# A change to a kernel

A Trainium2 kernel in raw Bass. Each change is traced through the code before it is run; then its result is given, and at the end why.

## The inputs

From the reference program:

~~~python
kernel_name = 'mk_gps_d1_gnn_r8_dd3b99'
~~~

The reference program's inputs, by name, type and shape:

~~~text
x: float32 [2500, 256]
src: int32 [42500]
dst: int32 [42500]
L0_gnn_W0: float32 [512, 256]
L0_gnn_b0: float32 [256]
L0_gnn_W1: float32 [512, 256]
L0_gnn_b1: float32 [256]
L0_gnn_W2: float32 [512, 256]
L0_gnn_b2: float32 [256]
L0_gnn_Wf: float32 [1024, 256]
L0_gnn_bf: float32 [256]
L0_mix_Wqkv: float32 [256, 768]
L0_mix_Wout: float32 [256, 256]
L0_mix_gamma: float32 [256]
L0_ffn_U_i: float32 [256, 256]
L0_ffn_V_i: float32 [256, 256]
L0_ffn_b_i: float32 [256]
L0_ffn_U_f: float32 [256, 256]
L0_ffn_V_f: float32 [256, 256]
L0_ffn_b_f: float32 [256]
L0_ffn_U_c: float32 [256, 256]
L0_ffn_V_c: float32 [256, 256]
L0_ffn_b_c: float32 [256]
L0_ffn_U_o: float32 [256, 256]
L0_ffn_V_o: float32 [256, 256]
L0_ffn_b_o: float32 [256]
~~~

## The kernel

This version passes the check below. Parts that the changes do not touch are left out, as marked.

~~~python
import concourse.bass as bass
from concourse import mybir
from contextlib import ExitStack
F32 = mybir.dt.float32
FP16 = mybir.dt.float16
I32 = mybir.dt.int32
U32 = mybir.dt.uint32
ALU = mybir.AluOpType
ACT = mybir.ActivationFunctionType
AX = mybir.AxisListType
ds = bass.ds
def graph_layer_kernel(nc, x, src, dst, W0, b0, W1, b1, W2, b2, Wf, bf, Wqkv, Wout, gamma,
                       U_i, V_i, b_i, U_f, V_f, b_f, U_c, V_c, b_c, U_o, V_o, b_o, out):
    P = nc.NUM_PARTITIONS
    N, D = x.shape
    E = src.shape[0]
    KH = D // P
    NT = -(-N // P)
    NP = NT * P
    LAST = N - (NT - 1) * P
    HEADS, DH = 8, 32
    SCALE = DH ** -0.5
    EPS = 1e-5
    LAYERS = 3
    G, GR = 4, 32
    UG, SU = 6, 3
    BG = UG * SU
    NG = BG * (-(-N // (BG * G)))
    NU = NG // UG
    ND = NG * G
    US = NT * G
    ET = -(-E // P)
    EL = E - (ET - 1) * P
    ER = (E - P) // GR + 2
    EB = -(-ER // P)
    NGP = -(-NG // 64) * 64
    HG = NGP // 2
    CW = 512
    CHUNKS = [(c, min(CW, ND - c)) for c in range(0, ND, CW)]
    CH, L, UN = 32, 80, 8
    USED = -(-N // L)
    WARM = 3
    SKIP = UN
    COARSE = 7 * UN
    TOL = 2.0 ** -15
    TC = 4
    GW = KH * CH
    assert CH * L == NP and (NT - 2) % 3 == 0
    y_dram = nc.dram_tensor("y_dram", (NP, 2 * D), FP16, kind="Internal").ap()
    ctx = ExitStack()
    with ctx:
        def sb(name, shape, dt):
            return ctx.enter_context(nc.sbuf_tensor(name, shape, dt))
        def sem(name):
            return ctx.enter_context(nc.semaphore(name))
        ps = [ctx.enter_context(nc.psum_tensor(f"bank{i}", [P, 512], F32)) for i in range(8)]
        X = sb("X", [P, NT, D], F32)
        hT = sb("hT", [P, KH, NP], F32)
        AT = sb("AT", [P, NT, ND], FP16)
        Yp = sb("Yp", [P, NT, 2, D], FP16)
        rz = sb("rz", [P, ND + ND // 2], F32)
        inv = rz[:, 0:ND]
# ... lines 63 to 65 left out
        tmp = sb("tmp", [P, KH, CW], F32)
        ident = sb("ident", [P, P], F32)
        ones_h = sb("ones_h", [P, P], FP16)
        ones_f = sb("ones_f", [P, P], F32)
# ... lines 70 to 75 left out
        flag = sb("flag", [1, 4], I32)
# ... lines 77 to 79 left out
        gen_iota = sb("gen_iota", [P, CW], I32)
        gen_src = sb("gen_src", [P, 1], U32)
        gen_dst = sb("gen_dst", [P, 1], I32)
        gen_col = sb("gen_col", [P, 1], F32)
        norms = sb("norms", [P, 3], F32)
        bound = sb("bound", [P, 3], F32)
        scale = sb("scale", [P, LAYERS, 2], I32)
        scale_f = scale[:, :, :].bitcast(F32)
        expo = sb("expo", [P, 1], I32)
        degree = sb("degree", [1, 4, 8], F32)
        at32 = AT[:, :, :].rearrange("p a b -> p (a b)").bitcast(F32)
        yp32 = Yp[:, :, :, :].rearrange("p a b c -> p (a b c)").bitcast(F32)
        cut = [0]
        def early(n):
            cut[0] += n
            return at32[:, cut[0] - n:cut[0]]
        wqkv = early(KH * 3 * D).rearrange("p (k n) -> p k n", k=KH)
        wout = early(KH * D).rearrange("p (k n) -> p k n", k=KH)
        gam = early(D)
# ... lines 99 to 117 left out
        def build(n32):
            cut2[0] += n32
            assert cut2[0] <= ND + ND // 2
            return rz[:, cut2[0] - n32:cut2[0]]
        onehot_u = build(2 * BG * US // 2).bitcast(FP16).rearrange("p (b g n) -> p b g n", b=2, g=BG)
        onehot_a = build(2 * BG * P // 2).bitcast(FP16).rearrange("p (b g n) -> p b g n", b=2, g=BG)
# ... lines 124 to 130 left out
        inside = sb("inside", [P, NGP], FP16)
# ... lines 132 to 165 left out
        h_hi = st[:, 12 * GW:13 * GW].bitcast(FP16).rearrange("p (b n) -> p b n", b=2)
        h_lo = st[:, 13 * GW:14 * GW].bitcast(FP16).rearrange("p (b n) -> p b n", b=2)
        names = """x_last_loaded wmix_loaded mixvec_loaded edges_loaded bias_loaded
        const_ready iota_ready x_bn x_stat var_done std_done rstd_done xn_ready xt_done xt_copied
        kv_done k_copied kmax_done kmaxb_ready kshift_done kexp_done v_copied v_ones ctx_done
        ctx_den ctx_norm ctx_tr ctx_trc ctxw_done ctxw_copied
        q_done qmax_done qsub_done qexp_done qsum_done qrec_done qn_done qt_done qt_copied
        att_done att_copied att_bn att_stats att_std att_rstd att_n att_added bf_added
        raw_set dve_step first_ready less_done starts_sum start_lo start_ready row_hot edge_fields fields_done
        inside_ready pair_ready hot_ready counts_done counts_stored
        cnt_done inv_a inv_done some_done
        wd_done y_done y_hi y_lo cat_added agg_done u_done t1_done t2_done t3_done h_done
        mean2_done norm_ready norm_sum scale_ready
        std2_done rstd2_done x2_bn x2_stat xn2_ready xt2_done xt2_copied
        u_loaded v_loaded gb_loaded g_done g_stored g_wrap v_hi v_lo st_init
        cg_done ci_done co_done gg_done gi_done go_done hc_done c_done tc_done hhi_done h_f32
        hlo_done end_diff end_total end_max end_tr end_flag shift_c noted
        gen_cols gen_hots gen_used y_stored gen_iota_ready graph_flag
        scan_done ht_done y_added out_stored warm_done""".split()
        S = {n: sem(n) for n in names}
# ... lines 186 to 191 left out
        XT = -(-(NT - 1) // (LAYERS + 1))
        ST, FT = 8, 12
        block = ctx.enter_context(nc.Block())
        def col(t):
            return slice(t * P, (t + 1) * P)
        NC = len(CHUNKS)
        def degree_bank(c):
            return ps[(4 + c) % 8]
        def edge_tiles(eng, body):
            body(0, P, True, False)
            with eng.Fori(1, ET - 1) as t:
                body(t, P, False, False)
            body(ET - 1, EL, False, True)
# ... lines 205 to 228 left out
        TW = TC * L
        def gate_input_order(transpose, gates):
            t = 0
            for s in range(-1, NP // TW):
                while t < min(NT, -(-(s + 2) * TW // P)):
                    transpose(t)
                    t += 1
                if s >= 0:
                    gates(s)
# ... lines 238 to 340 left out
                def body(t, rows, first, last):
                    n = p * ET + t
                    pool.wait_ge(S["gen_used"], n + 1)
                    if rows == P:
                        s_, d_ = src[ds(t * P, P)], dst[ds(t * P, P)]
                    else:
                        s_, d_ = src[(ET - 1) * P:E], dst[(ET - 1) * P:E]
                    pool.dma_start(gen_src[0:rows, :], s_.bitcast(U32).rearrange("(p o) -> p o", o=1)) \
                        .then_inc(S["gen_edges", p // NC], 16)
                    pool.dma_start(gen_dst[0:rows, :], d_.rearrange("(p o) -> p o", o=1)) \
                        .then_inc(S["gen_edges", p // NC], 16)
                    if gather:
                        pool.wait_ge(S["gen_edges", p // NC], (t + (p % NC * ET + 1)) * 32)
                        pool.sem_inc(S["noted"], 1)
                        nc.gpsimd.indirect_dma_start(
                            out=gen_rows[0:rows, :], out_offset=None, in_=y_dram[:, :],
                            in_offset=bass.IndirectOffsetOnAxis(ap=gen_src[0:rows, 0:1], axis=0)) \
                            .then_inc(S["gen_gathered", p // NC], 16)
# ... lines 359 to 374 left out
            def transposed_copies(done, copied, dest):
                for t in range(NT):
                    act.wait_ge(S[done], t + 1)
                    nc.scalar.copy(dest[:, :, col(t)], ps[t % 2][:, 0:D].rearrange("p (k n) -> p k n", k=KH)) \
                        .then_inc(S[copied], 1)
# ... lines 380 to 414 left out
            def first_parts(l):
                act.wait_ge(S["scale_ready"], l + 1)
                for t in range(NT):
                    n = l * NT + t
                    act.wait_ge(S["y_done"], n + 1)
                    nc.scalar.activation(Yp[:, t, 0, :], ps[t % 2][:, 0:D], ACT.Identity,
                                         scale=scale_f[:, l, 0:1]).then_inc(S["y_hi"], 1)
# ... lines 422 to 440 left out
            def copy_transposed(t):
                act.wait_ge(S["xt2_done"], t + 1)
                nc.scalar.copy(hT[:, :, col(t)], ps[4 + t % 2][:, 0:D].rearrange("p (k n) -> p k n", k=KH)) \
                    .then_inc(S["xt2_copied"], 1)
            def store_gates(s):
                for b in range(3 * KH):
                    n = s * 3 * KH + b
                    act.wait_ge(S["g_done"], n + 1)
                    dest = xg[:, 0:L, b * CH + TC * s:b * CH + TC * s + TC].rearrange("p t c -> p c t")
                    nc.scalar.activation(dest, ps[n % 4][:, 0:TW].rearrange("p (c t) -> p c t", c=TC),
                                         ACT.Identity, bias=gcol[:, b // KH, b % KH:b % KH + 1]) \
                        .then_inc(S["g_stored"], 1)
# ... lines 453 to 472 left out
        def _(dve):
# ... lines 474 to 477 left out
            nc.vector.memset(v1[:, :, :, P:P + 1], 1.0).then_inc(S["v_ones"], 1)
            def norm_stats(data, ready, done, stats):
                for t in range(NT):
                    ready(t)
                    if t >= 2:
                        dve.wait_ge(S[stats], t - 1)
                    nc.vector.bn_stats(bn6[:, t % 2, :], data[:, t, :]).then_inc(S[done], 1)
                    dve.wait_ge(S[done], t + 1)
                    nc.vector.bn_aggr(stat[:, t, :], bn6[:, t % 2, :]).then_inc(S[stats], 1)
                dve.wait_ge(S[stats], NT)
            def x_ready(t):
                if t % XT == 0 and t < NT - 1:
                    dve.wait_ge(S["x_loaded", t // XT], 16)
                if t == NT - 1:
                    dve.wait_ge(S["x_last_loaded"], 16)
            norm_stats(X, x_ready, "x_bn", "x_stat")
            nc.vector.tensor_scalar(mean[:, :], stat[:, :, 1], EPS, None, ALU.add).then_inc(S["var_done"], 1)
            dve.wait_ge(S["std_done"], 1)
            nc.vector.reciprocal(rstd[:, :], rstd[:, :]).then_inc(S["rstd_done"], 1)
            dve.wait_ge(S["rstd_done"], 1)
            for t in range(NT):
                if t >= 2:
                    dve.wait_ge(S["xt_done"], t - 1)
                nc.vector.tensor_scalar(xn[:, t % 2], X[:, t, :], stat[:, t, 0:1], rstd[:, t:t + 1],
                                        ALU.subtract, ALU.mult).then_inc(S["xn_ready"], 1)
            done = [0]
            log_p, log_g = P.bit_length() - 1, G.bit_length() - 1
            def step(ins):
                done[0] += 1
                ins.then_inc(S["dve_step"], 1)
                dve.wait_ge(S["dve_step"], done[0])
            def rows_below():
                dve.wait_ge(S["edges_loaded"], 96)
                nc.vector.tensor_copy(first[:, :], draw[:, :, 0]).then_inc(S["first_ready"], 1)
                dve.wait_ge(S["first_ready"], 1)
                dve.wait_ge(S["iota_ready"], 12)
                for b in range(EB):
                    nc.vector.tensor_scalar(less[:, b, :], begin[:, :], first[:, b:b + 1], None, ALU.is_gt) \
                        .then_inc(S["less_done"], 1)
            def source_fields():
                nc.vector.tensor_scalar(f_i, sraw, log_p, log_g, ALU.arith_shift_right, ALU.arith_shift_left) \
                    .then_inc(S["edge_fields"], 1)
                nc.vector.tensor_scalar(f_j, draw, G - 1, None, ALU.bitwise_and).then_inc(S["edge_fields"], 1)
                dve.wait_ge(S["edge_fields"], 2)
                nc.vector.tensor_tensor(f_i, f_i, f_j, ALU.bitwise_or).then_inc(S["edge_fields"], 1)
                dve.wait_ge(S["edge_fields"], 3)
                nc.vector.tensor_copy(edge_u, f_i).then_inc(S["edge_fields"], 1)
            def other_fields():
                nc.vector.tensor_scalar(sraw, sraw, P - 1, None, ALU.bitwise_and).then_inc(S["edge_fields"], 1)
                nc.vector.tensor_scalar(draw, draw, log_g, None, ALU.arith_shift_right).then_inc(S["edge_fields"], 1)
                dve.wait_ge(S["edge_fields"], 6)
                nc.vector.tensor_copy(edge_a, sraw).then_inc(S["edge_fields"], 1)
                nc.vector.tensor_copy(edge_g, draw).then_inc(S["edge_fields"], 1)
            def start_rows():
                dve.wait_ge(S["starts_sum"], 1)
                for h in range(2):
                    nc.vector.tensor_scalar(start[:, h * HG:(h + 1) * HG], ps[h][:, 0:HG], -1.0, 0.0,
                                            ALU.add, ALU.max).then_inc(S["start_ready"], 1)
                dve.wait_ge(S["start_ready"], 2)
                for b in range(EB):
                    nc.vector.tensor_scalar(less[:, b, :], start[:, :], row_no[:, b:b + 1], None, ALU.is_equal) \
                        .then_inc(S["row_hot"], 1)
            def window_pairs():
                dve.wait_ge(S["fields_done"], 3)
                for h in range(2):
                    g_ = slice(h * HG, (h + 1) * HG)
                    nc.vector.tensor_tensor(inside[:, g_], ps[6 + h][:, 0:HG], group[:, g_], ALU.is_equal) \
                        .then_inc(S["inside_ready"], 1)
                for h in range(2):
                    g_ = slice(h * HG, (h + 1) * HG)
                    nc.vector.tensor_copy(pair_u[:, g_, :], ps[h][:, 0:HG].unsqueeze(2).to_broadcast([P, HG, 2])) \
                        .then_inc(S["pair_ready"], 1)
                dve.wait_ge(S["inside_ready"], 2)
                for h in range(2):
                    g_ = slice(h * HG, (h + 1) * HG)
                    nc.vector.scalar_tensor_tensor(out=pair_a[:, g_, :],
                                                   in0=ps[4 + h][:, 0:HG].unsqueeze(2).to_broadcast([P, HG, 2]),
                                                   scalar=1.0,
                                                   in1=inside[:, g_].unsqueeze(2).to_broadcast([P, HG, 2]),
                                                   op0=ALU.add, op1=ALU.mult).then_inc(S["pair_ready"], 1)
            def weight_norms(l):
                dve.wait_ge(S["wd_loaded", l], 16)
                dve.wait_ge(S["wcat_loaded", l], 16)
                lower, d_ = Wcat[:, l % 2, :, 0:D], Wd[:, l % 2]
                nc.vector.tensor_tensor(d_, d_, lower, ALU.subtract).then_inc(S["wd_done"], 1)
                dve.wait_ge(S["wd_done"], l + 1)
                square = tmp[:, 0, 0:KH * D] if l == 0 else squares
                sq = square.rearrange("p (k n) -> p k n", k=KH)
                for i, w_ in enumerate((d_, lower)):
                    step(nc.vector.tensor_tensor(sq, w_, w_, ALU.mult))
                    step(nc.vector.tensor_reduce(norms[:, i:i + 1], sq, AX.XY, ALU.add))
                step(nc.vector.tensor_tensor(square[:, 0:KH], bcol[:, l, :], bcol[:, l, :], ALU.mult))
                nc.vector.tensor_reduce(norms[:, 2:3], square[:, 0:KH], AX.X, ALU.add) \
                    .then_inc(S["norm_ready"], 1)
            def set_scale(l):
                dve.wait_ge(S["norm_sum"], l + 1)
                total = ps[1][:, 0:3]
                step(nc.vector.tensor_tensor(bound[:, 1:2], bound[:, 0:1], total[:, 1:2], ALU.mult))
                step(nc.vector.tensor_scalar(expo[:, :], bound[:, 1:2].bitcast(I32), 23, None,
                                             ALU.arith_shift_right))
                step(nc.vector.tensor_scalar(expo[:, :], expo[:, :], -125.0, None, ALU.add))
                step(nc.vector.tensor_scalar(expo[:, :], expo[:, :], 1, None, ALU.arith_shift_right))
                step(nc.vector.tensor_scalar(expo[:, :], expo[:, :], -1.0, 15.0 + 127.0, ALU.mult, ALU.add))
                step(nc.vector.tensor_scalar(expo[:, :], expo[:, :], 127.0, None, ALU.min))
                step(nc.vector.tensor_scalar(scale[:, l, 0:1], expo[:, :], 23, None, ALU.arith_shift_left))
                step(nc.vector.tensor_scalar(expo[:, :], expo[:, :], -1.0, 254.0, ALU.mult, ALU.add))
                step(nc.vector.tensor_scalar(scale[:, l, 1:2], expo[:, :], 23, None, ALU.arith_shift_left))
                step(nc.vector.tensor_copy(norms[:, :], total))
                step(nc.vector.tensor_tensor(bound[:, 1:2], norms[:, 0:1], norms[:, 1:2], ALU.add))
                step(nc.vector.tensor_tensor(bound[:, 1:2], bound[:, 1:2], bound[:, 0:1], ALU.mult))
                step(nc.vector.tensor_scalar(bound[:, 1:2], bound[:, 1:2], 2.0, None, ALU.mult))
                step(nc.vector.tensor_tensor(bound[:, 0:1], bound[:, 1:2], norms[:, 2:3], ALU.add))
                step(nc.vector.tensor_scalar(bound[:, 0:1], bound[:, 0:1], 2.0, None, ALU.mult))
                nc.vector.tensor_scalar(bound[:, 0:1], bound[:, 0:1], 1.0, None, ALU.mult) \
                    .then_inc(S["scale_ready"], 1)
# ... lines 593 to 603 left out
                    other_fields()
                if t == ST + 2:
                    start_rows()
                if t == FT + 4:
                    window_pairs()
            dve.wait_ge(S["bias_loaded"], 48)
            step(nc.vector.memset(bound[:, :], float(D)))
            weight_norms(0)
            set_scale(0)
            dve.wait_ge(S["kmaxb_ready"], 1)
            for t in range(NT):
                rows = LAST if t == NT - 1 else P
                if t >= 2:
                    dve.wait_ge(S["kexp_done"], t - 1)
                nc.vector.tensor_tensor(kshift[0:rows, t % 2], kraw[0:rows, t, :], kmaxb[0:rows],
                                        ALU.subtract).then_inc(S["kshift_done"], 1)
            dve.wait_ge(S["ctx_done"], NT)
            dve.wait_ge(S["iota_ready"], 5)
            for k in range(KH):
                nc.vector.reciprocal(den[:, 2 * k:2 * k + 1], ps[2 + k][:, P:P + 1]).then_inc(S["ctx_den"], 1)
                dve.wait_ge(S["ctx_den"], 2 * k + 1)
                nc.vector.tensor_scalar(den[:, 2 * k + 1:2 * k + 2], den[:, 2 * k:2 * k + 1], SCALE, None,
                                        ALU.mult).then_inc(S["ctx_den"], 1)
                dve.wait_ge(S["ctx_den"], 2 * k + 2)
                nc.vector.scalar_tensor_tensor(out=ctxn[:, k, :], in0=ps[2 + k][:, 0:P],
                                               scalar=den[:, 2 * k + 1:2 * k + 2], in1=hmask,
                                               op0=ALU.mult, op1=ALU.mult).then_inc(S["ctx_norm"], 1)
            def heads(ap):
                return ap.rearrange("p (h c) -> p h c", c=DH)
            def spread(ap):
                return ap.unsqueeze(2).to_broadcast([P, HEADS, DH])
            for t in range(NT + 3):
# ... lines 636 to 650 left out
                if was:
                    dve.wait_ge(S["qsum_done"], t)
                    nc.vector.reciprocal(qmx[:, c, 2, :], qmx[:, c, 1, :]).then_inc(S["qrec_done"], 1)
                if t >= 3:
                    dve.wait_ge(S["att_copied"], t - 2)
# ... lines 656 to 658 left out
                if was:
# ... lines 660 to 662 left out
                    nc.vector.tensor_tensor(heads(qn[:, c]), heads(qs[:, c]), spread(qmx[:, c, 2, :]),
                                            ALU.mult).then_inc(S["qn_done"], 1)
                if t >= 3:
                    dve.wait_ge(S["att_bn"], t - 2)
# ... lines 667 to 669 left out
            dve.wait_ge(S["att_std"], 1)
            nc.vector.reciprocal(rstd[:, :], rstd[:, :]).then_inc(S["att_rstd"], 1)
            dve.wait_ge(S["att_rstd"], 1)
            dve.wait_ge(S["bf_added"], 1)
            def second_part(l, t):
                n = l * NT + t
                if l < LAYERS:
                    dve.wait_ge(S["y_hi"], n + 1)
                    nc.vector.scalar_tensor_tensor(out=Yp[:, t, 1, :], in0=ps[t % 2][:, 0:D],
                                                   scalar=scale_f[:, l, 0:1], in1=Yp[:, t, 0, :],
                                                   op0=ALU.mult, op1=ALU.subtract).then_inc(S["y_lo"], 1)
                else:
                    dve.wait_ge(S["y_done"], n + 1)
# ... lines 683 to 694 left out
            for t in range(NT + 1):
# ... lines 696 to 699 left out
                if t:
                    dve.wait_ge(S["att_n"], t)
                    nc.vector.scalar_tensor_tensor(out=X[:, t - 1, :], in0=att[:, t - 1, :],
                                                   scalar=rstd[:, t - 1:t], in1=X[:, t - 1, :],
                                                   op0=ALU.mult, op1=ALU.add).then_inc(S["att_added"], 1)
                    second_part(0, t - 1)
            def halves(ap, count):
                return ap.rearrange("p (n o) -> p n o", o=2).unsqueeze(1).to_broadcast([P, BG, count, 2])
            dve.wait_ge(S["pair_ready"], 4)
            for n in range(NG // BG):
                if n >= 2:
                    dve.wait_ge(S["counts_done"], (n - 1) * SU)
                g_ = slice(n * BG, (n + 1) * BG)
                for hot, iota, pair, w in ((onehot_u, iota_u, pair_u, US), (onehot_a, iota_a, pair_a, P)):
                    nc.vector.tensor_tensor(hot[:, n % 2].rearrange("p g (n o) -> p g n o", o=2),
                                            halves(iota[:, :], w // 2),
                                            pair[:, g_, :].unsqueeze(2).to_broadcast([P, BG, w // 2, 2]),
                                            ALU.is_equal).then_inc(S["hot_ready"], 1)
            def bounds(c, n):
                c0, w = CHUNKS[c]
                dve.wait_ge(S["cnt_done"], n)
                nc.vector.tensor_scalar(tmp[:, c % 2, 0:w], degree_bank(c)[:, 0:w], 1.0, None, ALU.max) \
                    .then_inc(S["inv_a"], 1)
                nc.vector.tensor_scalar(some[:, c0:c0 + w], degree_bank(c)[:, 0:w], 1.0, None, ALU.min) \
                    .then_inc(S["some_done"], 1)
            def inverse(c, n):
                c0, w = CHUNKS[c]
                dve.wait_ge(S["inv_a"], n)
                nc.vector.reciprocal(inv[:, c0:c0 + w], tmp[:, c % 2, 0:w]).then_inc(S["inv_done"], 1)
            for c, (c0, w) in enumerate(CHUNKS):
                bank = degree_bank(c)[0:1, 0:w]
                dve.wait_ge(S["cnt_done"], c + 1)
                for row, op in enumerate((ALU.add, ALU.max)):
                    nc.vector.tensor_reduce(degree[:, row, c:c + 1], bank, AX.X, op).then_inc(S["dve_step"], 1)
            done[0] += 2 * NC
            dve.wait_ge(S["dve_step"], done[0])
            step(nc.vector.tensor_reduce(degree[:, 2, 0:1], degree[:, 0, 0:NC], AX.X, ALU.add))
            step(nc.vector.tensor_reduce(degree[:, 2, 1:2], degree[:, 1, 0:NC], AX.X, ALU.max))
            step(nc.vector.tensor_scalar(degree[:, 2, 2:3], degree[:, 2, 0:1], float(E), None, ALU.is_equal))
            step(nc.vector.tensor_scalar(degree[:, 2, 3:4], degree[:, 2, 1:2], 2048.0, None, ALU.is_lt))
            nc.vector.tensor_tensor(flag[0:1, 1:2], degree[:, 2, 2:3], degree[:, 2, 3:4], ALU.mult) \
                .then_inc(S["graph_flag"], 1)
            for c in range(NC):
                bounds(c, c + 1)
                inverse(c, c + 1)
            def hot_rows(p):
                c0, w = CHUNKS[p % NC]
                def body(t, rows, first, last):
                    n = p * ET + t
                    dve.wait_ge(S["gen_edges", p // NC], (t + (p % NC * ET + 1)) * 32)
                    nc.vector.tensor_scalar(gen_col[0:rows, :], gen_dst[0:rows, :], -float(c0), None, ALU.add) \
                        .then_inc(S["gen_cols"], 1)
                    dve.wait_ge(S["gen_cols"], n + 1)
                    nc.vector.tensor_scalar(gen_hot[0:rows, 0:w], gen_iota[0:rows, 0:w], gen_col[0:rows, 0:1],
                                            None, ALU.is_equal).then_inc(S["gen_hots"], 1)
                edge_tiles(dve, body)
            for l in range(LAYERS + 1):
# ... lines 757 to 760 left out
                    break
                if l == 0:
                    dve.wait_ge(S["graph_flag"], 1)
                    exact = dve.value_load(flag[0:1, 1:2], min_val=0, max_val=1)
                    with dve.If(exact < 1):
                        dve.wait_ge(S["gen_iota_ready"], 1)
                        for c in range(NC):
                            hot_rows(c)
                            bounds(c, NC + c + 1)
                            inverse(c, NC + c + 1)
                        dve.wait_ge(S["inv_done"], 2 * NC)
                        dve.nop()
                    dve.nop()
                dve.wait_ge(S["inv_done"], len(CHUNKS))
                for c, (c0, w) in enumerate(CHUNKS):
                    m = l * len(CHUNKS) + c
                    with dve.If(exact < 1):
                        hot_rows(NC + m)
                        dve.nop()
                    dve.wait_ge(S["agg_done"], m + 1)
                    if c:
                        dve.wait_ge(S["h_done"], m * KH)
                    else:
                        dve.wait_ge(S["y_lo"], (l + 1) * NT)
                    for k in range(KH):
                        nc.vector.scalar_tensor_tensor(
                            out=tmp[:, k, 0:w], in0=ps[(2 if c % 2 == 0 else 6) + k][:, 0:w],
                            scalar=scale_f[:, l, 1:2], in1=inv[:, c0:c0 + w], op0=ALU.mult, op1=ALU.mult) \
                            .then_inc(S["t1_done"], 1)
                    dve.wait_ge(S["u_done"], m + 1)
                    for k in range(KH):
                        dve.wait_ge(S["t1_done"], m * KH + k + 1)
                        nc.vector.tensor_tensor(tmp[:, k, 0:w], tmp[:, k, 0:w], ps[4 + k][:, 0:w],
                                                ALU.add).then_inc(S["t2_done"], 1)
                    for k in range(KH):
                        dve.wait_ge(S["t2_done"], m * KH + k + 1)
                        nc.vector.scalar_tensor_tensor(out=tmp[:, k, 0:w], in0=tmp[:, k, 0:w],
                                                       scalar=bcol[:, l, k:k + 1], in1=some[:, c0:c0 + w],
                                                       op0=ALU.add, op1=ALU.mult).then_inc(S["t3_done"], 1)
                    if l + 1 < LAYERS and c == 1:
                        weight_norms(l + 1)
                    if l + 1 < LAYERS and c == 2:
                        set_scale(l + 1)
            dve.wait_ge(S["x2_stat"], NT)
            nc.vector.tensor_scalar(mean[:, :], stat[:, :, 1], EPS, None, ALU.add).then_inc(S["mean2_done"], 1)
            dve.wait_ge(S["std2_done"], 1)
            nc.vector.reciprocal(rstd[:, :], rstd[:, :]).then_inc(S["rstd2_done"], 1)
            dve.wait_ge(S["rstd2_done"], 1)
            for t in range(NT):
                if t >= 2:
                    dve.wait_ge(S["xt2_done"], t - 1)
                nc.vector.tensor_scalar(xn2[:, t % 2], X[:, t, :], stat[:, t, 0:1], rstd[:, t:t + 1],
                                        ALU.subtract, ALU.mult).then_inc(S["xn2_ready"], 1)
            dve.wait_ge(S["v_loaded"], 48)
            nc.vector.tensor_copy(Vhi, Vraw).then_inc(S["v_hi"], 1)
# ... lines 816 to 827 left out
            def kc(ap):
                return ap.rearrange("p (k c) -> p k c", k=KH)
            before = hist[:, :, 0:CH * L].rearrange("p k (c t) -> p k c t", t=L)
            behind = hist[:, :, 1:CH * L + 1].rearrange("p k (c t) -> p k c t", t=L)
            def steps(r, first, end, full):
                with dve.Fori(first // UN, end // UN) as j:
                    n = r * L + j * UN - SKIP
                    for u in range(UN):
# ... lines 836 to 842 left out
                        nc.vector.tensor_tensor_scan(pairs[:, new].rearrange("p n o -> p (n o)"),
                                                     factors.rearrange("p n o -> p (n o)"),
                                                     terms.rearrange("p n o -> p (n o)"),
                                                     0.0, ALU.mult, ALU.add).then_inc(S["c_done"], 1)
                        dve.wait_ge(S["tc_done"], n + (u + 1))
                        nc.vector.tensor_tensor(h_hi[:, new], go, tc, ALU.mult) \
# ... lines 849 to 854 left out
            def after(r, look):
# ... lines 856 to 858 left out
                if look is not None:
# ... lines 860 to 864 left out
                    nc.vector.tensor_reduce(moved[:, 0:1], diff[:, :, :, 1:USED], AX.XYZ, ALU.max,
                                            apply_absolute_value=True).then_inc(S["end_max"], 1)
                    dve.wait_ge(S["end_tr"], look)
                    nc.vector.tensor_reduce(warm[:, 0:1], ps[6][0:1, 0:P], AX.X, ALU.max) \
# ... lines 869 to 888 left out
        def _(pe):
            def transposes(ready, done, copied, src_):
                for t in range(NT):
                    pe.wait_ge(S[ready], t + 1)
                    if t >= 2:
                        pe.wait_ge(S[copied], t - 1)
                    for k in range(KH):
                        ins = nc.tensor.transpose(ps[t % 2][:, col(k)], src_[:, t % 2, col(k)], ident[:, :])
                    ins.then_inc(S[done], 1)
            pe.wait_ge(S["iota_ready"], 10)
            transposes("xn_ready", "xt_done", "xt_copied", xn)
            def node_product(bank, t, w, off=0):
                for k in range(KH):
                    ins = nc.tensor.matmul(bank[:, off:off + w.shape[2]], hT[:, k, col(t)], w[:, k, :],
                                           start=(k == 0), stop=(k == KH - 1))
                return ins
            def sum_norms(l):
                pe.wait_ge(S["norm_ready"], l + 1)
                nc.tensor.matmul(ps[1][:, 0:3], ones_f[:, :], norms[:, :], start=True, stop=True) \
                    .then_inc(S["norm_sum"], 1)
# ... lines 909 to 927 left out
                                ins = nc.tensor.matmul(ps[bank + h][:, 0:HG], f[:, b, :],
                                                       less[:, b, h * HG:(h + 1) * HG],
                                                       start=(b == 0), stop=(b == EB - 1))
                        ins.then_inc(S["fields_done"], 1)
            def q_product(t):
                if t >= 2:
                    pe.wait_ge(S["qsub_done"], t - 1)
                node_product(ps[t % 2], t, wqkv[:, :, 0:D]).then_inc(S["q_done"], 1)
            pe.wait_ge(S["pair_ready"], 4)
            sum_norms(0)
            q_product(0)
            pe.wait_ge(S["scale_ready"], 1)
            q_product(1)
            pe.wait_ge(S["v_copied"], NT)
            pe.wait_ge(S["v_ones"], 1)
            for t in range(NT):
                rows = LAST if t == NT - 1 else P
                pe.wait_ge(S["kexp_done"], t + 1)
                for k in range(KH):
                    ins = nc.tensor.matmul(ps[2 + k][:, 0:P + 1], kexp[0:rows, t % 2, col(k)],
                                           v1[0:rows, t, k, :], start=(t == 0), stop=(t == NT - 1))
# ... lines 949 to 978 left out
            def y_tiles(l):
                if l < LAYERS:
                    pe.wait_ge(S["wcat_loaded", l], 16)
                pe.wait_ge(S["wf_loaded", l], 16)
                if l < LAYERS:
                    pe.wait_ge(S["scale_ready"], l + 1)
                for t in range(NT):
                    n = l * NT + t
                    if l and t * P % CW == 0:
                        pe.wait_ge(S["h_done"], ((l - 1) * NC + t * P // CW + 1) * KH)
                    if n >= 2:
                        pe.wait_ge(S["cat_added"], n - 1)
                    if l < LAYERS:
                        ins = node_product(ps[t % 2], t, Wcat[:, l % 2, :, :])
                    else:
                        ins = node_product(ps[t % 2], t, Wcat[:, l % 2, :, D:2 * D], D)
                    ins.then_inc(S["y_done"], 1)
            pe.wait_ge(S["qsub_done"], NT)
            y_tiles(0)
            for n in range(NU):
                if n % SU == 0:
                    pe.wait_ge(S["hot_ready"], 2 * (n // SU + 1))
                if n >= 4:
                    pe.wait_ge(S["counts_stored"], n - 3)
                for i in range(UG):
                    g = n % SU * UG + i
                    ins = nc.tensor.matmul(ps[n % 4][:, i * US:(i + 1) * US], onehot_a[:, n // SU % 2, g, :],
                                           onehot_u[:, n // SU % 2, g, :], start=True, stop=True)
                ins.then_inc(S["counts_done"], 1)
            def degrees(c):
                c0, w = CHUNKS[c]
                for s in range(NT):
                    ins = nc.tensor.matmul(degree_bank(c)[:, 0:w], ones_h[:, :], AT[:, s, c0:c0 + w],
                                           start=(s == 0), stop=(s == NT - 1))
                ins.then_inc(S["cnt_done"], 1)
            def edge_products(p, outs):
                w = CHUNKS[p % NC][1]
                def body(t, rows, first, last):
                    n = p * ET + t
                    pe.wait_ge(S["gen_hots"], n + 1)
                    if p >= NC:
                        pe.wait_ge(S["gen_gathered", p // NC], (t + (p % NC * ET + 1)) * 16)
                    for i, (bank, lhs, begin, end) in enumerate(outs):
                        ins = nc.tensor.matmul(bank[:, 0:w], lhs[0:rows], gen_hot[0:rows, 0:w],
                                               start=first and begin, stop=last and end)
                    ins.then_inc(S["gen_used"], 1)
                edge_tiles(pe, body)
            pe.wait_ge(S["counts_stored"], NU)
            for c in range(NC):
                degrees(c)
            for l in range(LAYERS + 1):
                if l:
                    y_tiles(l)
                if l == LAYERS:
                    break
                if l == 0:
                    pe.wait_ge(S["graph_flag"], 1)
                    exact = pe.value_load(flag[0:1, 1:2], min_val=0, max_val=1)
                    with pe.If(exact < 1):
                        pe.sem_inc(S["gen_used"], 1)
                        pe.wait_ge(S["some_done"], NC)
                        for c in range(NC):
                            edge_products(c, [(degree_bank(c), ones_h, True, True)])
                            pe.drain().then_inc(S["cnt_done"], 1)
                        pe.wait_ge(S["some_done"], 2 * NC)
                        pe.drain()
                    pe.nop()
                pe.wait_ge(S["y_lo"], (l + 1) * NT)
                pe.wait_ge(S["wd_done"], l + 1)
                for c, (c0, w) in enumerate(CHUNKS):
# ... lines 1049 to 1052 left out
                    def block_products(s, start, stop):
                        for part in range(2):
                            for k in range(KH):
                                lhs = Yp[:, ds(s, 1), part, col(k)].rearrange("p s n -> p (s n)")
                                rhs = AT[:, ds(s, 1), c0:c0 + w].rearrange("p s n -> p (s n)")
                                ins = nc.tensor.matmul(ps[base + k][:, 0:w], lhs, rhs,
                                                       start=start and part == 0, stop=stop and part == 1)
                        return ins
                    with pe.If(exact > 0):
                        block_products(0, True, False)
                        with pe.Fori(0, (NT - 2) // 3) as j:
                            for s in range(1, 4):
                                block_products(j * 3 + s, False, False)
                        block_products(NT - 1, False, True).then_inc(S["agg_done"], 1)
                    with pe.Else():
                        edge_products(NC + m, [(ps[base + k], gen_rows[:, part * D + k * P:part * D + (k + 1) * P],
# ... lines 1069 to 1072 left out
                    else:
                        pe.wait_ge(S["some_done"], NC)
                    for k in range(KH):
                        for h in range(KH):
# ... lines 1077 to 1081 left out
            def transpose(t):
                pe.wait_ge(S["xn2_ready"], t + 1)
                if t >= 2:
                    pe.wait_ge(S["xt2_copied"], t - 1)
                for k in range(KH):
                    ins = nc.tensor.transpose(ps[4 + t % 2][:, col(k)], xn2[:, t % 2, col(k)], ident[:, :])
                ins.then_inc(S["xt2_done"], 1)
            def gate_products(s):
                pe.wait_ge(S["xt2_copied"], min(NT, -(-(s + 1) * TW // P)))
                if s == 0:
                    pe.wait_ge(S["u_loaded"], 48)
                for b in range(3 * KH):
                    n = s * 3 * KH + b
                    if n >= 4:
                        pe.wait_ge(S["g_stored"], n - 3)
                    for k in range(KH):
                        ins = nc.tensor.matmul(ps[n % 4][:, 0:TW], Ucat[:, k, col(b)],
                                               hT[:, k, s * TW:(s + 1) * TW], start=(k == 0), stop=(k == KH - 1))
                    ins.then_inc(S["g_done"], 1)
# ... lines 1101 to 1103 left out
            def preload(u, t):
                row = xg[:, ds(t, 1), :].rearrange("p t n -> p (t n)")
                for g in range(3):
                    nc.tensor.matmul(ps[2 * g + u % 2][:, 0:GW], ident[:, :], row[:, g * GW:(g + 1) * GW],
                                     start=True, stop=False, skip_group_check=True)
            def steps(r, first, end, full):
                with pe.Fori(first // UN, end // UN) as j:
                    nh = r * (L + 1) + j * UN - SKIP
                    for u in range(UN):
                        def add(b, h, weights, last=False):
                            bank, o = ps[b // KH * 2 + u % 2], b % KH * CH
                            for k in range(KH):
                                for i, w in enumerate(weights):
                                    ins = nc.tensor.matmul(bank[:, o:o + CH], w[:, k, col(b)],
                                                           h[:, u % 2, k * CH:(k + 1) * CH], start=False,
                                                           stop=last and k == KH - 1, skip_group_check=True)
                            return ins
                        pe.wait_ge(S["hhi_done"], nh + (u + 1))
                        if not full:
                            for pair, done in (((2, 3), "cg_done"), ((0, 1), "ci_done"), ((4, 5), "co_done")):
                                if done == "co_done":
                                    pe.wait_ge(S["hlo_done"], nh + (u + 1))
                                for b in pair:
                                    ins = add(b, h_hi, (Vhi,), True)
                                ins.then_inc(S[done], 1)
                            preload(u + 1, j * UN + (u + 1))
                            continue
# ... lines 1131 to 1142 left out
            def after(r, look):
                if look is not None:
                    pe.wait_ge(S["end_max"], look)
                    nc.tensor.transpose(ps[6][0:1, 0:P], moved[:, 0:1], ident[:, :]).then_inc(S["end_tr"], 1)
# ... lines 1147 to 1156 left out
_INS = ["x", "src", "dst", "L0_gnn_W0", "L0_gnn_b0", "L0_gnn_W1", "L0_gnn_b1", "L0_gnn_W2", "L0_gnn_b2",
# ... lines 1158 to 1160 left out
def kernel(**inputs):
# ... lines 1162 to 1166 left out
    for name in _INS:
        a = np.ascontiguousarray(inputs[name])
        arrays[f"in_{name}"] = a
        args.append(nc.dram_tensor(f"in_{name}", a.shape, mybir.dt.from_np(a.dtype), kind="ExternalInput").ap())
    out = nc.dram_tensor("out", inputs["x"].shape, F32, kind="ExternalOutput").ap()
# ... lines 1172 to 1175 left out
~~~

## The check

Each version is built for the chip and then run in the instruction-level simulator with its race detector on. The run must end, and the outputs must be finite and agree with the reference within bounds. A version can fail by a data race, a semaphore race, a deadlock, NaN or inf, wrong values, a read of memory that it has not written, or a refusal by the build. The simulator fills memory that was never written with NaN and refuses most reads of bytes that still belong to an earlier tile.

## Change 1, to the kernel above

~~~diff
--- before.py
+++ after.py
@@ -86,7 +86,7 @@
         scale = sb("scale", [P, LAYERS, 2], I32)
         scale_f = scale[:, :, :].bitcast(F32)
         expo = sb("expo", [P, 1], I32)
-        degree = sb("degree", [1, 4, 8], F32)
+        counted = sb("counted", [P, 2], F32)
         at32 = AT[:, :, :].rearrange("p a b -> p (a b)").bitcast(F32)
         yp32 = Yp[:, :, :, :].rearrange("p a b c -> p (a b c)").bitcast(F32)
         cut = [0]
@@ -172,7 +172,7 @@
         q_done qmax_done qsub_done qexp_done qsum_done qrec_done qn_done qt_done qt_copied
         att_done att_copied att_bn att_stats att_std att_rstd att_n att_added bf_added
         raw_set dve_step first_ready less_done starts_sum start_lo start_ready row_hot edge_fields fields_done
-        inside_ready pair_ready hot_ready counts_done counts_stored
+        inside_ready inside_sum counted_all pair_ready hot_ready counts_done counts_stored
         cnt_done inv_a inv_done some_done
         wd_done y_done y_hi y_lo cat_added agg_done u_done t1_done t2_done t3_done h_done
         mean2_done norm_ready norm_sum scale_ready
@@ -548,6 +548,7 @@
                     nc.vector.tensor_copy(pair_u[:, g_, :], ps[h][:, 0:HG].unsqueeze(2).to_broadcast([P, HG, 2])) \
                         .then_inc(S["pair_ready"], 1)
                 dve.wait_ge(S["inside_ready"], 2)
+                nc.vector.tensor_reduce(counted[:, 0:1], inside[:, :], AX.X, ALU.add).then_inc(S["inside_sum"], 1)
                 for h in range(2):
                     g_ = slice(h * HG, (h + 1) * HG)
                     nc.vector.scalar_tensor_tensor(out=pair_a[:, g_, :],
@@ -610,6 +611,9 @@
             step(nc.vector.memset(bound[:, :], float(D)))
             weight_norms(0)
             set_scale(0)
+            dve.wait_ge(S["counted_all"], 1)
+            step(nc.vector.tensor_scalar(counted[0:1, 1:2], ps[7][0:1, 0:1], float(E), None, ALU.is_equal))
+            nc.vector.tensor_copy(flag[0:1, 1:2], counted[0:1, 1:2]).then_inc(S["graph_flag"], 1)
             dve.wait_ge(S["kmaxb_ready"], 1)
             for t in range(NT):
                 rows = LAST if t == NT - 1 else P
@@ -718,30 +722,17 @@
             def bounds(c, n):
                 c0, w = CHUNKS[c]
                 dve.wait_ge(S["cnt_done"], n)
-                nc.vector.tensor_scalar(tmp[:, c % 2, 0:w], degree_bank(c)[:, 0:w], 1.0, None, ALU.max) \
+                nc.vector.tensor_scalar(inv[:, c0:c0 + w], degree_bank(c)[:, 0:w], 1.0, None, ALU.max) \
                     .then_inc(S["inv_a"], 1)
                 nc.vector.tensor_scalar(some[:, c0:c0 + w], degree_bank(c)[:, 0:w], 1.0, None, ALU.min) \
                     .then_inc(S["some_done"], 1)
-            def inverse(c, n):
+            def inverse(c):
                 c0, w = CHUNKS[c]
-                dve.wait_ge(S["inv_a"], n)
-                nc.vector.reciprocal(inv[:, c0:c0 + w], tmp[:, c % 2, 0:w]).then_inc(S["inv_done"], 1)
-            for c, (c0, w) in enumerate(CHUNKS):
-                bank = degree_bank(c)[0:1, 0:w]
-                dve.wait_ge(S["cnt_done"], c + 1)
-                for row, op in enumerate((ALU.add, ALU.max)):
-                    nc.vector.tensor_reduce(degree[:, row, c:c + 1], bank, AX.X, op).then_inc(S["dve_step"], 1)
-            done[0] += 2 * NC
-            dve.wait_ge(S["dve_step"], done[0])
-            step(nc.vector.tensor_reduce(degree[:, 2, 0:1], degree[:, 0, 0:NC], AX.X, ALU.add))
-            step(nc.vector.tensor_reduce(degree[:, 2, 1:2], degree[:, 1, 0:NC], AX.X, ALU.max))
-            step(nc.vector.tensor_scalar(degree[:, 2, 2:3], degree[:, 2, 0:1], float(E), None, ALU.is_equal))
-            step(nc.vector.tensor_scalar(degree[:, 2, 3:4], degree[:, 2, 1:2], 2048.0, None, ALU.is_lt))
-            nc.vector.tensor_tensor(flag[0:1, 1:2], degree[:, 2, 2:3], degree[:, 2, 3:4], ALU.mult) \
-                .then_inc(S["graph_flag"], 1)
+                nc.vector.reciprocal(inv[:, c0:c0 + w], inv[:, c0:c0 + w]).then_inc(S["inv_done"], 1)
+            dve.wait_ge(S["counts_done"], NU)
             for c in range(NC):
                 bounds(c, c + 1)
-                inverse(c, c + 1)
+            dve.wait_ge(S["inv_a"], NC)
             def hot_rows(p):
                 c0, w = CHUNKS[p % NC]
                 def body(t, rows, first, last):
@@ -767,17 +758,19 @@
                         for c in range(NC):
                             hot_rows(c)
                             bounds(c, NC + c + 1)
-                            inverse(c, NC + c + 1)
-                        dve.wait_ge(S["inv_done"], 2 * NC)
+                        dve.wait_ge(S["inv_a"], 2 * NC)
                         dve.nop()
                     dve.nop()
-                dve.wait_ge(S["inv_done"], len(CHUNKS))
+                    inverse(0)
+                    inverse(1)
                 for c, (c0, w) in enumerate(CHUNKS):
                     m = l * len(CHUNKS) + c
                     with dve.If(exact < 1):
                         hot_rows(NC + m)
                         dve.nop()
                     dve.wait_ge(S["agg_done"], m + 1)
+                    if l == 0:
+                        dve.wait_ge(S["inv_done"], c + 1)
                     if c:
                         dve.wait_ge(S["h_done"], m * KH)
                     else:
@@ -797,6 +790,8 @@
                         nc.vector.scalar_tensor_tensor(out=tmp[:, k, 0:w], in0=tmp[:, k, 0:w],
                                                        scalar=bcol[:, l, k:k + 1], in1=some[:, c0:c0 + w],
                                                        op0=ALU.add, op1=ALU.mult).then_inc(S["t3_done"], 1)
+                    if l == 0 and c + 2 < NC:
+                        inverse(c + 2)
                     if l + 1 < LAYERS and c == 1:
                         weight_norms(l + 1)
                     if l + 1 < LAYERS and c == 2:
@@ -934,8 +929,12 @@
                     pe.wait_ge(S["qsub_done"], t - 1)
                 node_product(ps[t % 2], t, wqkv[:, :, 0:D]).then_inc(S["q_done"], 1)
             pe.wait_ge(S["pair_ready"], 4)
+            pe.wait_ge(S["inside_sum"], 1)
             sum_norms(0)
+            nc.tensor.matmul(ps[7][:, 0:1], ones_f[:, :], counted[:, 0:1], start=True, stop=True) \
+                .then_inc(S["counted_all"], 1)
             q_product(0)
+            pe.wait_ge(S["graph_flag"], 1)
             pe.wait_ge(S["scale_ready"], 1)
             q_product(1)
             pe.wait_ge(S["v_copied"], NT)
@@ -995,16 +994,6 @@
                     ins.then_inc(S["y_done"], 1)
             pe.wait_ge(S["qsub_done"], NT)
             y_tiles(0)
-            for n in range(NU):
-                if n % SU == 0:
-                    pe.wait_ge(S["hot_ready"], 2 * (n // SU + 1))
-                if n >= 4:
-                    pe.wait_ge(S["counts_stored"], n - 3)
-                for i in range(UG):
-                    g = n % SU * UG + i
-                    ins = nc.tensor.matmul(ps[n % 4][:, i * US:(i + 1) * US], onehot_a[:, n // SU % 2, g, :],
-                                           onehot_u[:, n // SU % 2, g, :], start=True, stop=True)
-                ins.then_inc(S["counts_done"], 1)
             def degrees(c):
                 c0, w = CHUNKS[c]
                 for s in range(NT):
@@ -1023,9 +1012,22 @@
                                                start=first and begin, stop=last and end)
                     ins.then_inc(S["gen_used"], 1)
                 edge_tiles(pe, body)
+            for n in range(NU):
+                if n % SU == 0:
+                    pe.wait_ge(S["hot_ready"], 2 * (n // SU + 1))
+                if n >= 4:
+                    pe.wait_ge(S["counts_stored"], n - 3)
+                for i in range(UG):
+                    g = n % SU * UG + i
+                    ins = nc.tensor.matmul(ps[n % 4][:, i * US:(i + 1) * US], onehot_a[:, n // SU % 2, g, :],
+                                           onehot_u[:, n // SU % 2, g, :], start=True, stop=True)
+                ins.then_inc(S["counts_done"], 1)
+                for c in range(NC - 1):
+                    if n == -(-(CHUNKS[c][0] + CW) // (UG * G)) + 3:
+                        pe.wait_ge(S["counts_stored"], n - 3)
+                        degrees(c)
             pe.wait_ge(S["counts_stored"], NU)
-            for c in range(NC):
-                degrees(c)
+            degrees(NC - 1)
             for l in range(LAYERS + 1):
                 if l:
                     y_tiles(l)
~~~

### Trace

**1. Hunks in order.**
- `degree` [1,4,8] goes and `counted` [P,2] F32 arrives.
- Semaphores `inside_sum` and `counted_all` are added.
- `window_pairs` gains a `tensor_reduce` of `inside` into `counted[:, 0:1]`.
- After `set_scale(0)`, DVE waits `counted_all`, compares `ps[7][0:1, 0:1]` with E, and writes `flag` with `graph_flag`.
- `bounds` writes `inv` directly instead of `tmp`. `inverse` works in place. The degree reductions go. Waits on `counts_done` NU and `inv_a` NC arrive.
- In the layer loop, `inverse` is spread over chunks with `inv_done` c+1 waits at l == 0.
- PE gains waits on `inside_sum` and `graph_flag`, and a one-column matmul into bank 7.
- The counting loop moves below two definitions and runs `degrees(c)` for c < NC-1 inside; `degrees(NC - 1)` runs after it.

**2. Sizes.** NP = 2560 and NT = 20. `onehot_u` takes 1440 words and `onehot_a` 2304, 3744 in all. The `build` assertion therefore needs ND ≥ 2496. Since ND is a multiple of 72, it is 2520 or 2592. N is 2500, from `x`; N in 2449..2520 gives NG = 630, NU = 105, ND = 2520, NC = 5. That value is traced. `degree_bank` is then 4, 5, 6, 7, 0. The chunk widths are 512 four times, then 472. With ND = 2592, NC would be 6 and c = 4 would need n = 110 of NU = 108, so `degrees(4)` would be skipped. N above 2520 is the only way there, and the printed lines do not show it.

**3. The new sum.** The two `inside` writes raise `inside_ready` to 2, and `dve.wait_ge(S["inside_ready"], 2)` stands before the reduce. It sums 640 fp16 zeros and ones into fp32, so nothing is rounded. `counted[:, 0:1]` is written on all 128 partitions before `inside_sum`, and PE waits on that before its matmul. `ones_f` is the operand `sum_norms(0)` already uses just before.

**4. Is bank 7 free?** Its printed earlier user is the fields product, read by DVE as `ps[6 + h]`. Those reads complete at `inside_ready` 2, which precedes `inside_sum`. The k/v products' banks lie in unseen lines. DVE then reads bank 7 after `counted_all`. Meanwhile PE can issue only `q_product(0)` into bank 0, as `pe.wait_ge(S["graph_flag"], 1)` holds the rest. The Trainium skill's PSUM page makes concurrent access by two engines to one bank and quadrant an error; this wait keeps that from arising.

**5. Deadlock around the flag?** DVE: `norm_ready`, wait `norm_sum`, `scale_ready`, wait `counted_all`, `graph_flag`. PE: `norm_sum`, `counted_all`, q(0), wait `graph_flag`, wait `scale_ready`. PE's increments precede its waits in the order DVE needs them, so no cycle forms. The `step` helper takes its number from `done[0]`, and the removed reductions drop both their increments and `done[0] += 2 * NC`.

**6. Does the flag mean the same?** A window slot counts for group g only when its edge's group equals g, so each edge is counted at most once; the sum is E only when all are covered. Padded groups 630..639 exceed any destination's group, assuming `group` numbers them in order (its fill is unseen). A group has 128 slots, so no degree reaches 2048 and the dropped max test is redundant. The sum passes through fp32 as an exact integer. `tensor_copy` of 0 or 1 into the I32 flag converts the value.

**7. Early `degrees(c)`.** Unit n covers 24 columns. The trigger is ceil((c0+512)/24)+3: 25, 46, 67, 89 for c = 0..3, all below 105. At n = 25 the wait is `counts_stored` ≥ 22, covering columns 0..527 against the 0..511 read. At n = 89 it is 86, covering 0..2063 against 1536..2047. Later stores touch columns from 528 and 2064, disjoint. This needs stores that complete in unit order. The store body is unseen, yet the bank reuse wait `n - 3` has the same meaning.

**8. Are banks 4..7 free at n = 25?** PE has waited `hot_ready` 18 at n = 24. DVE issues those hot writes after its attention loops, which waited on `att_copied`, `att_n` and the rest. Attention's PSUM results have therefore been read. Stores at that time read banks 0..3 only. `degrees(4)` writes bank 0 after `counts_stored` 105. No overlap remains.

**9. `inv` over the one-hots.** Could `bounds(0)` overwrite one-hot bytes in `rz` still read by PE? `cnt_done` 1 now arrives during counting, so that alone would be insufficient. `dve.wait_ge(S["counts_done"], NU)` before the loop closes it: all 105 units' matmuls have finished. PE reaches 105 using `hot_ready`, already issued, and the stores, so DVE's wait is reachable. PE's early degree products wait on nothing from DVE.

**10. In-place reciprocal.** `inv_a` reaches 5 before `inverse` reads `inv`; DVE's read-after-write has its semaphore. At l = 0, `inverse(0)` and `inverse(1)` bring `inv_done` to 2. c = 0 waits 1, and its tail issues `inverse(2)`. c = 1 waits 2 and issues `inverse(3)`. c = 2 waits 3 and issues `inverse(4)`. c = 4 waits 5. Layers 1 and 2 follow that wait. Nothing inverts a chunk twice.

**11. `some` and the degree banks.** `some` is read in t3 after `u_done`; PE's u products wait `some_done` NC. Banks 6 and 7, reused for aggregation at c = 1, come after that wait on PE. Banks 2 and 3 at c = 0 were released by `counts_stored` NU. The loss of ordering formerly carried by the late `graph_flag` is thus covered for PE.

**12. The other branch and space.** If `exact` is 0, PE waits `some_done` NC before rewriting degree banks, and DVE waits `inv_a` 2·NC before inverting; the counts agree. SBUF shrinks slightly. Where Pool waits on `graph_flag` is left out.

**13. Forecast.** No fault is found on the printed lines. The riskiest new access is `bounds` writing `inv` over the one-hot buffers, closed by `dve.wait_ge(S["counts_done"], NU)`. Next is the early `degrees(c)`, closed by `pe.wait_ge(S["counts_stored"], n - 3)`. Residual doubt lies in unseen uses of bank 7 and of the earlier flag. A pass is expected.

Verdict before the run: it passes the check (chance of passing: 84 in 100).

### Result

The version passed the check. It also gave the right result on a Trainium2 chip.

## Why change 1 passed

A near version failed with a data race:

~~~text
PsumBankConflict: PSUM bank conflict (core 0): DVE READ(bank1) and the earlier PE WRITE(bank1) both use PSUM bank 1, partitions 0-31, and nothing orders them: the earlier instruction is PE instruction #170 and engine DVE is only synchronized with PE instructions through #169.
Prior Instruction I-5936 :  PE Matmult out=[dt.float32@bank1_set+4:[[512, 128], [1, 1]]] in=[dt.float32@counted_set:[[2, 128], [1, 1]], dt.float32@ones_f_set:[[128, 128], [1, 128]]] start_tensor_calc=True stop_tensor_calc=True tile_size=(128, 128) tile_position=(0, 0)  update:S[counted_all]++1
[cut]
~~~

From that version to this one:

~~~diff
--- before.py
+++ after.py
@@ -613,5 +613,5 @@
             set_scale(0)
             dve.wait_ge(S["counted_all"], 1)
-            step(nc.vector.tensor_scalar(counted[0:1, 1:2], ps[1][0:1, 4:5], float(E), None, ALU.is_equal))
+            step(nc.vector.tensor_scalar(counted[0:1, 1:2], ps[7][0:1, 0:1], float(E), None, ALU.is_equal))
             nc.vector.tensor_copy(flag[0:1, 1:2], counted[0:1, 1:2]).then_inc(S["graph_flag"], 1)
             dve.wait_ge(S["kmaxb_ready"], 1)
@@ -932,5 +932,5 @@
             pe.wait_ge(S["inside_sum"], 1)
             sum_norms(0)
-            nc.tensor.matmul(ps[1][:, 4:5], ones_f[:, :], counted[:, 0:1], start=True, stop=True) \
+            nc.tensor.matmul(ps[7][:, 0:1], ones_f[:, :], counted[:, 0:1], start=True, stop=True) \
                 .then_inc(S["counted_all"], 1)
             q_product(0)
~~~

The easiest place to break was the bank for the new one-column matmul. PE issues it straight after `sum_norms(0)`, whose product in `ps[1][:, 0:3]` DVE reads in `set_scale(0)` after waiting only `norm_sum`. DVE waits `counted_all` only after `set_scale(0)`, so PE's second write can run while DVE reads `total`.

The near version put that write in `ps[1][:, 4:5]`. Its message names exactly this matmul (`counted_set`, `ones_f_set`, `update:S[counted_all]++1`) as PE #170, with DVE synchronized only through #169. #169 is likely the `sum_norms` matmul, and the DVE read is likely one of `total`; the cut message does not print it. Columns 0 to 2 and column 4 are disjoint, but the rule goes by bank and 32-partition quadrant, not by address. The message applies it, and the Trainium skill's PSUM page states it for the chip, with collisions measured at disjoint columns.

In this version the write goes to `ps[7][:, 0:1]`, so it shares no bank with `total`. DVE's earlier reads of bank 7, `ps[6 + h]`, end before `inside_ready` 2, hence before `inside_sum`. DVE reads the sum after `counted_all`, and PE goes past `q_product(0)` only after `graph_flag`. `q_product(1)`, which writes bank 1, waits `scale_ready`.

The trace in hindsight. The forecast was right. Step 4 decided it: bank 7's earlier reads end before `inside_sum`, and the `graph_flag` wait guards the later read. It did not name the pair the near version failed on, DVE reading `total` in bank 1 while the new matmul is written; choosing bank 7 removes that pair. Recounted: triggers 25, 46, 67 and 89, store waits 22 and 86 covering 528 and 2064 columns, and `inv_done` 2 then up to 5 all hold for the ND of 2520. Step 4's k/v banks, step 6's `group`, steps 7 and 8's stores and part of step 11 rested on left-out lines. The pass settles the doubts about bank 7 and the flag for the tested input; the `exact` 0 branch is not known to have been run.

To carry over. When an added matmul follows one whose PSUM result another engine reads, check that the reader's wait covers the added matmul, that the added matmul waits until the reader is done (as `q_product(1)` does with `scale_ready`), or that it targets another bank or other quadrants; disjoint columns of one bank on the same quadrants do not help.
